# A change to a kernel

A Trainium2 kernel in raw Bass. Each change is traced through the code before it is run; then its result is given, and at the end why.

## The inputs

The reference program's inputs, by name, type and shape:

~~~text
x: float32 [3125, 128]
src: int32 [103125]
dst: int32 [103125]
edge_attr_64: float32 [103125, 64]
L0_gnn_W1: float32 [128, 128]
L0_gnn_b1: float32 [128]
L0_gnn_W2: float32 [128, 128]
L0_gnn_b2: float32 [128]
L1_gnn_W_in: float32 [128, 128]
L1_gnn_b_in: float32 [128]
L1_gnn_W_out: float32 [128, 128]
L1_gnn_b_out: float32 [128]
L1_gnn_w_ih: float32 [384, 256]
L1_gnn_w_hh: float32 [384, 128]
L1_gnn_b_ih: float32 [384]
L1_gnn_b_hh: float32 [384]
L2_gnn_u: float32 [64, 64]
L2_gnn_w1: float32 [256, 256]
L2_gnn_b1: float32 [256]
L2_gnn_w2: float32 [256, 256]
L2_gnn_b2: float32 [256]
L2_gnn_w3: float32 [256, 128]
L2_gnn_b3: float32 [128]
L3_gnn_Ws0: float32 [128, 256]
L3_gnn_Wn0: float32 [128, 256]
L3_gnn_b0: float32 [256]
L3_gnn_Ws1: float32 [256, 128]
L3_gnn_Wn1: float32 [256, 128]
L3_gnn_b1: float32 [128]
~~~

## The kernel

This version passes the check below. Parts that the changes do not touch are left out, as marked.

~~~python
from contextlib import ExitStack
import concourse.bass as bass
from concourse import mybir
F32 = mybir.dt.float32
F32R = mybir.dt.float32r
BF16 = mybir.dt.bfloat16
FP16 = mybir.dt.float16
U8 = mybir.dt.uint8
I32 = mybir.dt.int32
ALU = mybir.AluOpType
ACT = mybir.ActivationFunctionType
AX = mybir.AxisListType
N = 3125
E = 103125
D = 128
DE = 64
LO, HI = 125, 25
BW = 5
NBK = N // BW
# ... lines 20 to 29 left out
NE = N // EW
# ... lines 31 to 33 left out
EPP = E // LO
GE = 33
NG = E // GE
GP = EPP // GE
# ... lines 38 to 43 left out
CH = 392
NC = 8
NP = CH * NC
# ... lines 47 to 55 left out
assert LO * HI == N and EPP * LO == E and GP * GE == EPP and NBK * BW == N and NQ * QL == NBK and NE * EW == N and NGP * 2 - 1 == NE
def gnn_program(nc, x, src, dst, edge_attr, p, out):
    with ExitStack() as ctx:
        def sb(name, shape, dt):
            return ctx.enter_context(nc.sbuf_tensor(name, shape, dt))
        def sem(name):
            return ctx.enter_context(nc.semaphore(name))
# ... lines 63 to 65 left out
        rowb = sb("rowb", [D, NP], F32)
# ... lines 67 to 71 left out
        ident = sb("ident", [128, 128], F32)
# ... lines 73 to 77 left out
        tmp = sb("tmp", [D, 4, CH], F32)
        n_small = sb("n_small", [LO, 144], F32)
        dis_col = sb("dis_col", [LO, HI], F32)
        in_inv = sb("in_inv", [LO, HI], F32)
        out_inv = sb("out_inv", [LO, HI], F32)
        small = sb("small", [D, 16], F32)
        ones_bf = small[:, 11:12].bitcast(BF16)[:, 0:1]
        row_junk = tmp[:LO, :, :].rearrange("p a b -> p (a b)").bitcast(U8)[:, 0:NP]
        f_cur = sb("f_cur", [LO, 2, 2, D], F32R)
        dis_tmp = tmp[:LO, 3, 0:HI]
# ... lines 88 to 93 stand in the diff
        before = free[:, 0:GP * NS * 2].bitcast(BF16).rearrange("p (g b) -> p g b", g=GP)
        at_free = GP * NS * 2 + 700
        block_no = free[:, at_free:at_free + NS * 2].bitcast(FP16)
        last_dst = free[:, at_free + 2000:at_free + 2000 + GP * 4].bitcast(F32)
        unsorted = free[:, at_free + 4000:at_free + 4000 + EPP * 4].bitcast(F32)
        dst_i = free[:, at_free + 8000:at_free + 8000 + EPP * 4].bitcast(I32)
        dst_next = free[:, at_free + 12000:at_free + 12000 + EPP * 4].bitcast(I32)
        lists_i = f_hi[:, :, :].rearrange("p a b -> p (a b)").bitcast(I32)[:, 0:NQ * 2 * SLOTS]
# ... lines 102 to 111 left out
        rowb_bf = rowb[:, :].bitcast(BF16)
        tmp_f = tmp[:, :, :].rearrange("p a b -> p (a b)")
# ... lines 114 to 134 left out
        wt = {n: wl1[:, (i + 3) * D:(i + 4) * D] for i, n in enumerate(w_order)}
# ... lines 136 to 160 left out
        g_rows = tmp[:LO, 0, 0:2 * D]
        g_rows_r = f_cur[:, 0, :, :].rearrange("p a f -> p (a f)")
# ... lines 163 to 168 left out
        g_flag = small[0:1, 15:16].bitcast(I32)
        s = {n: sem(n) for n in (
            "edges_in x_in w_in const_made far_made tail_out table_out last_made starts_made idx_made pool_w dve_w act_w "
            "slots_clean list_made list_t list_kept lo_hot key_hot dst_hot unit_made unit_kept ea_made ea_kept deg_t "
            "deg_read raw_in raw_t raw_kept xt_made xt_kept f_hi_made f_lo_made nodes_made set_d_ready set_d_used "
            "set_a_ready set_a_used sum_kept fm_done fm_kept fm_more pre_made gate_h norm_t norm_var norm_sd norm_scale "
            "norm_za norm_zd norm_back xt_a xt_d g_redo row_made row_kept dis_ready in_ready out_ready row_counted "
            "pads_made y_made tile_conv tile_t tile_ev_a tile_ev_d f_cur_made rows_used tsum_kept gates_done gate_r gate_z "
# ... lines 177 to 188 stand in the diff
        def wait_stored(eng, k):
            eng.wait_ge(out_done[k % 3], 16 * (k // 3 + 1))
        class Count:
            def __init__(self):
                self.n = 0
            def next(self):
                self.n += 1
                return self.n
        def units_until(g):
            return sum(1 for u in UNITS if u[0] <= g)
# ... lines 199 to 202 left out
        def chunk(c):
            return slice(c * CH, (c + 1) * CH) if isinstance(c, int) else bass.ds(c * CH, CH)
# ... lines 205 to 218 left out
        GROUPS = [(g, min(4, HI - g)) for g in range(0, HI, 4)]
        NGR = len(GROUPS)
        NORM_BANK = ((2, 3, 4, 5, 6, 7, 2), (4, 5, 6, 4, 5, 6, 5), (5, 6, 7, 5, 6, 7, 2), (4, 5, 6, 7, 4, 5, 6))
        BACK_BANK = ((4, 5, 6, 7, 4, 5, 6), (7, 7, 7, 7, 7, 7, 7), (4, 5, 6, 7, 4, 5, 6))
        PARTS_OF = ((0, 3, 5, NGR), (0, 3, 5, NGR), (0, 3, 5, NGR), (0, 3, 5, NGR))
        ACT_SCALES = ((0, 1, 2, 3, 4, 5), (0, 1, 2), (3, 4), (0, 1, 2, 3, 4, 6))
        chunks_for = [-(-(g + n) * LO // CH) for g, n in GROUPS]
        def part_of(i, k):
            return max(p for p, first in enumerate(PARTS_OF[i][:-1]) if first <= k)
        def parts_until(i, part):
            return sum(len(b) - 1 for b in PARTS_OF[:i]) + part + 1
        def part_tiles(i, part):
            a, b = PARTS_OF[i][part], PARTS_OF[i][part + 1]
            return GROUPS[a][0], sum(GROUPS[b - 1])
        def n_place(i, part):
            g0, g1 = part_tiles(i, part)
            m = g1 - g0
            if i in (1, 2):
                two = 12 * (part % 2)
                return dict(stats=n_small[:, 0:6 * m].rearrange("p (h s) -> p h s", s=6), gap=in_inv[:, 0:m], sum=dis_col[:, 0:m],
                            var=n_small[:, 72:72 + m], sd=n_small[:, 84:84 + m],
                            scale=n_small[:, 96 + two:96 + two + m], shift=n_small[:, 120 + two:120 + two + m])
            whole = tmp[:LO, 3, :]
            places = {name: whole[:, (6 + j) * HI + g0:(6 + j) * HI + g1] for j, name in enumerate(("gap", "sum", "var", "sd", "scale", "shift"))}
            return dict(places, stats=whole[:, 6 * g0:6 * g1].rearrange("p (h s) -> p h s", s=6))
        def n_whole(name):
            j = ("gap", "sum", "var", "sd", "scale", "shift").index(name)
            return tmp[:LO, 3, (6 + j) * HI:(7 + j) * HI]
        def z_group(i, k):
            g, n = GROUPS[k]
# ... lines 249 to 256 left out
        def scaled_count(i, k):
            act_side = scaled_by_act(i, k)
            return sum(1 for a in range(i + 1) for b in range(NGR if a < i else k + 1) if scaled_by_act(a, b) == act_side)
# ... lines 260 to 263 left out
        def wait_back(eng, i, k):
            act_side = back_by_act(i, k)
            n = sum(1 for a in range(i + 1) for b in range(NGR if a < i else k + 1) if back_by_act(a, b) == act_side)
            eng.wait_ge(s["xt_a" if act_side else "xt_d"], n)
        def wait_back_all(eng, i, k=NGR - 1):
            for b in {k, max(k - 1, 0)}:
                wait_back(eng, i, b)
        def norm_columns(i, k, h):
            g, n = GROUPS[k]
            if i == 3 and n == 4:
                return wa[:, g * LO + h:(g + n) * LO:4]
            return wa[:, (g + h) * LO:(g + h + 1) * LO]
# ... lines 276 to 281 stand in the diff
        def rows_of_out(k):
            g, n = GROUPS[k]
            return out[g * LO:(g + n) * LO, :].rearrange("(p q) f -> p (q f)", q=n)
        def l2_hidden(st, c, m):
            return tmp[:, 2 * (c % 2) + m, :] if st else wb[:, chunk(2 * (c % 2) + m)]
# ... lines 287 to 292 stand in the diff
        def general_sources(pool, k, taken, after):
            source, target = GENERAL[k]
            with pool.If(taken):
                for name, value in after:
                    pool.wait_ge(s[name], value)
                nc.gpsimd.iota(node_no, pattern=[[1, NP]], base=0, channel_multiplier=0,
                               allow_small_or_imprecise_dtypes=True).then_inc(s["g_table_made"], 1)
                if isinstance(source, str):
                    nc.gpsimd.memset(g_rows[:, 0:D], 1.0).then_inc(s["g_table_made"], 1)
                else:
                    for part, f in enumerate((f_hi, f_lo)):
# ... lines 304 to 308 left out
                with pool.Fori(0, EPP) as j:
                    pool.wait_ge(s["g_used"], j + (EPP * k + 1))
                    pool.dma_start(g_key_i, target.rearrange("(p e) -> p e", p=LO)[:, bass.ds(j, 1)]).then_inc(g_loaded[k], 16)
                    if source == "attr":
                        pool.dma_start(g_rows[:, 0:DE],
                                       edge_attr.rearrange("(p e) f -> p (e f)", p=LO)[:, bass.ds(j * DE, DE)]).then_inc(g_rows_in[k], 16)
                    elif source != "ones":
                        pool.dma_start(g_idx, source.rearrange("(p e) -> p e", p=LO)[:, bass.ds(j, 1)]).then_inc(g_loaded[k], 16)
                        pool.wait_ge(g_loaded[k], j * 32 + 32)
                        pool.nop().then_inc(s["g_idx_seen"], 1)
                        nc.gpsimd.indirect_dma_start(g_rows, None, feat_d,
                                                     bass.IndirectOffsetOnAxis(g_idx, 0)).then_inc(g_rows_in[k], 16)
                pool.wait_ge(s["g_kept"], k + 1)
        def general_one_hots(dve, k, taken, keep):
            step = 16 if isinstance(GENERAL[k][0], str) else 32
            with dve.If(taken):
                dve.wait_ge(s["g_table_made"], 2 * k + 2)
                with dve.Fori(0, EPP) as j:
                    dve.wait_ge(g_loaded[k], j * step + step)
                    dve.wait_ge(s["g_used"], j + (EPP * k + 1))
                    nc.vector.tensor_copy(g_key, g_key_i).then_inc(s["g_key_made"], 1)
                    dve.wait_ge(s["g_key_made"], j + (EPP * k + 1))
# ... lines 331 to 337 stand in the diff
                last.then_inc(s["g_kept"], 1)
                dve.wait_ge(s["g_kept"], k + 1)
        def general_products(pe, k, taken, after):
            source = GENERAL[k][0]
            kind, rows = (F32, g_rows) if isinstance(source, str) else (F32R, g_rows_r)
            rows_of = {"attr": [slice(0, DE + 1)], "ones": [slice(0, D)]}.get(source if isinstance(source, str) else "", [slice(0, D), slice(D, 2 * D)])
            def column(j, first=False, final=False):
                pe.wait_ge(s["g_hot"], j + (EPP * k + 1))
# ... lines 346 to 352 stand in the diff
                                                start=first and i == 0, stop=final and i == len(rows_of) - 1)
                last.then_inc(s["g_used"], 1)
            with pe.If(taken):
                pe.wait_ge(s["g_table_made"], 2 * k + 2)
                for name, value in after:
                    pe.wait_ge(s[name], value)
                column(0, first=True)
                with pe.Fori(1, EPP - 1) as j:
                    column(j)
                column(EPP - 1, final=True)
# ... lines 363 to 367 left out
        def _(sp):
            sp.dma_start(dst_i[0:112, :], dst[0:112 * EPP].rearrange("(p e) -> p e", e=EPP)).then_inc(s["edges_in"], 16)
            sp.dma_start(dst_i[112:LO, :], dst[112 * EPP:E].rearrange("(p e) -> p e", e=EPP)).then_inc(s["edges_in"], 16)
            for k, ids in enumerate((dst, src)):
                for g0, g1 in ((0, BULK), (BULK, DIRECT)):
                    sp.dma_start(lists_d[g0:g1, k * SLOTS:(k + 1) * SLOTS],
                                 bass.AP(ids.tensor, GE * g0, ap=[[GE, g1 - g0], [1, SLOTS]])).then_inc(s["table_out"], 16)
            sp.wait_ge(s["starts_made"], 1)
            sp.wait_ge(s["slots_clean"], 1)
            for e in range(NE):
# ... lines 378 to 380 left out
                sp.dma_start(ea_in[e % RE][:, :, 0:DE], edge_attr[bass.ds(first, ECAP), :].rearrange("(p j) c -> p j c", j=TE)).then_inc(ea_ready[e % RE], 16)
                if e % 2 == 0:
                    sp.dma_start(dst_e[:, e % RE, :], dst[bass.ds(first, ECAP)].rearrange("(p j) -> p j", j=TE)).then_inc(dst_ready[e % RE], 16)
# ... lines 384 to 393 left out
                if e == X_FROM:
                    sp.wait_ge(s["fold_kept"], 2)
                if e >= X_FROM and (e - X_FROM) % 3 == 0 and (e - X_FROM) // 3 < HI:
                    h = (e - X_FROM) // 3
                    sp.dma_start(wa[:LO, h * D:(h + 1) * D], x[h * LO:(h + 1) * LO, :]).then_inc(s["x_in"], 16)
            taken = flag_of(sp)
            with sp.If(taken):
                sp.wait_ge(s["g_kept"], 1)
# ... lines 402 to 407 stand in the diff
            sp.dma_start(l2w1u, p["L2_gnn_w1"][D + DE:256, :]).then_inc(s["l2w_in"], 16)
            sp.dma_start(l2w3, p["L2_gnn_w3"].rearrange("(k p) n -> p k n", k=2)).then_inc(s["l2w_in"], 16)
            sp.wait_ge(s["gates_done"], 4 * NC - 2)
            sp.dma_start(l2w2, p["L2_gnn_w2"].rearrange("(k p) n -> p k n", k=2)).then_inc(s["l2w_in"], 16)
            sp.wait_ge(s["l2_y"], NC)
            sp.dma_start(ws0, p["L3_gnn_Ws0"]).then_inc(s["l3w_in"], 16)
            sp.dma_start(wn0, p["L3_gnn_Wn0"]).then_inc(s["l3w_in"], 16)
            sp.dma_start(ws1, p["L3_gnn_Ws1"].rearrange("(k p) n -> p k n", k=2)).then_inc(s["l3w_in"], 16)
            sp.dma_start(wn1, p["L3_gnn_Wn1"].rearrange("(k p) n -> p k n", k=2)).then_inc(s["l3w_in"], 16)
            for k, (g, n) in enumerate(GROUPS):
# ... lines 418 to 421 left out
            with sp.If(taken):
                sp.wait_ge(s["g_redo"], R_NODES + 8)
                for k, (g, n) in enumerate(GROUPS):
                    sp.dma_start(rows_of_out(k), wb[:LO, g * D:(g + n) * D]).then_inc(s["deg_again"], 16)
                sp.wait_ge(s["deg_again"], 39 + 16 * NGR)
        @block.gpsimd
        def _(pool):
# ... lines 429 to 431 left out
            nc.gpsimd.memset(ident[:, :], 0.0).then_inc(s["pool_w"], 1)
            nc.gpsimd.memset(ident_bf[:, :], 0.0).then_inc(s["pool_w"], 1)
            pool.wait_ge(s["pool_w"], 2)
            for m in (ident, ident_bf):
# ... lines 436 to 440 left out
            nc.gpsimd.memset(eaT[:, N:NP], 0.0).then_inc(s["pad_made"], 1)
# ... lines 442 to 453 left out
            for q in range(NQ):
                pool.wait_ge(s["idx_made"], q + 1)
                nc.gpsimd.indirect_dma_start(lists_i[:, q * 2 * SLOTS:(q + 1) * 2 * SLOTS], None, lists_d,
                                             bass.IndirectOffsetOnAxis(list_idx[:QL, q:q + 1], 0)).then_inc(list_in[q], 16)
            pool.wait_ge(s["flag_part"], 1)
            nc.gpsimd.memset(counts[:, :, N:NP], 0).then_inc(s["pad_made"], 1)
# ... lines 460 to 462 left out
            for k, c in enumerate((C_BIN, C_BOUT)):
# ... lines 464 to 468 left out
            for q in range(2):
                general_sources(pool, 1 + q, taken, [("sum_kept", NC * (q + 1)), ("row_counted", NC * (q + 1) + 1 - q), ("f_hi_made", NGR * (q + 1)), ("f_lo_made", NGR * (q + 1))])
            general_sources(pool, 3, taken, [("sum_kept", NC * 3), ("row_counted", HI)])
            pool.wait_ge(s["f_lo_made"], 3 * NGR)
            pool.wait_ge(s["f_hi_made"], 3 * NGR)
            def current(n, h, j):
                pool.wait_ge(s["rows_used"], n)
                for part, f in enumerate((f_hi, f_lo)):
                    tile = f[:, bass.ds(j, 1), :] if not isinstance(j, int) else f[:, j:j + 1, :]
# ... lines 478 to 487 left out
            for q in (3, 4):
                general_sources(pool, 3 + q, taken, [("sum_kept", NC * (q + 1)), ("f_hi_made", NGR * (q + 1)), ("f_lo_made", NGR * (q + 1))])
        @block.scalar
        def _(act):
            def col_load(c, ap, n):
                act.dma_start(cols[0:ap.shape[0] // n, c:c + n], ap.rearrange("(k p) -> p k", k=n)).then_inc(s["w_in"], 16)
            for k, ids in enumerate((dst, src)):
# ... lines 495 to 498 left out
            act.dma_start(dst_next[0:112, :], dst[1:112 * EPP + 1].rearrange("(p e) -> p e", e=EPP)).then_inc(s["next_in"], 16)
            act.dma_start(dst_next[112:LO - 1, :], dst[112 * EPP + 1:E - EPP + 1].rearrange("(p e) -> p e", e=EPP)).then_inc(s["next_in"], 16)
            act.dma_start(dst_next[LO - 1:LO, 0:EPP - 1], dst[E - EPP + 1:E].rearrange("(p e) -> p e", p=1)).then_inc(s["next_in"], 16)
            act.dma_start(dst_next[LO - 1:LO, EPP - 1:EPP], dst[E - 1:E].rearrange("(p e) -> p e", p=1)).then_inc(s["next_in"], 16)
            act.wait_ge(s["tail_out"], 64)
            for k in range(2):
                act.dma_start(lists_d[DIRECT:TROWS, k * SLOTS:(k + 1) * SLOTS],
                              bass.AP(tail_d.tensor, k * TAILP, ap=[[GE, TROWS - DIRECT], [1, SLOTS]])).then_inc(s["table_out"], 16)
# ... lines 507 to 521 left out
            nc.scalar.activation(small[:, 10:11], mean_w[:, :], ACT.Copy).then_inc(s["act_w"], 1)
            def keep_lists(q):
                for k, kept in enumerate((lo_list, key_list)):
                    act.wait_ge(s["list_t"], 2 * q + 2)
                    nc.scalar.activation(kept[:, q * QL:(q + 1) * QL, :],
                                         bank[7][:, :].bitcast(BF16)[:, k * 256:(k + 1) * 256].rearrange("p (j c) -> p c j", j=2)[:, 0:QL, :],
                                         ACT.Copy).then_inc(s["list_kept"], 1)
            def odd_list(e):
                first = act.value_load(starts_i[0:1, e:e + 1])
                act.dma_start(dst_e[:, e % RE, :], dst[bass.ds(first, ECAP)].rearrange("(p j) -> p j", j=TE)).then_inc(dst_ready[e % RE], 16)
            def keep_weights(step):
                if step < 3:
                    n = 4 if step < 2 else 1
                    act.wait_ge(s["raw_t"], step + 1)
                    nc.scalar.activation(wl1[:, (3 + 4 * step) * D:(3 + 4 * step + n) * D], bank[7][:, 0:n * D], ACT.Copy).then_inc(s["raw_kept"], 1)
                elif step == 3:
                    act.wait_ge(s["fold_made"], 1)
                    nc.scalar.activation(bias_f, bank[7][bias_rows, 0:3 * D], ACT.Copy).then_inc(s["bias_kept"], 1)
                else:
                    g, n = ((0, 4), (4, 2))[step - 4]
                    act.wait_ge(s["fold_made"], step - 2)
                    nc.scalar.activation(wl1[:, (3 + g) * D:(3 + g + n) * D], bank[7][:, 0:n * D], ACT.Copy).then_inc(s["fold_kept"], 1)
# ... lines 544 to 548 left out
            for g in range(NGP):
                for u, (ug, i, n) in enumerate(UNITS):
# ... lines 551 to 554 left out
                    nc.scalar.activation(counts[:, :, d0:d0 + n * BW],
                                         bank[u % UB][:LO, 0:n * BK].rearrange("p (d h) -> p h d", h=HI), ACT.Copy).then_inc(s["unit_kept"], 1)
# ... lines 557 to 560 left out
                nc.scalar.activation(eaT[0:DE + 1, 2 * g * EW:(2 * g + ne) * EW], bank[5 + g % 2][0:DE + 1, 0:ne * EW], ACT.Copy).then_inc(s["ea_kept"], 1)
# ... lines 562 to 568 left out
            nc.scalar.activation(dis_tmp[:, :], in_inv[:, :], ACT.Sqrt).then_inc(s["sqrt_made"], 1)
            taken = flag_of(act)
            with act.If(taken):
                act.wait_ge(s["in_ready"], 2)
                nc.scalar.activation(dis_tmp[:, :], in_inv[:, :], ACT.Sqrt).then_inc(s["sqrt_made"], 1)
            def first_high(k):
                g, n = GROUPS[k]
                act.wait_ge(s["nodes_made"], k + 1)
                nc.scalar.activation(f_hi[:, g:g + n, :], xs[:, g:g + n, :], ACT.Copy).then_inc(s["f_hi_made"], 1)
            def keep_x(i):
# ... lines 579 to 588 stand in the diff
                                     accum_out=out_inv[:, row]).then_inc(s["row_counted"], 1)
            def widen_set(q, pair, h, u, counting=True):
                c = pair * 2 + h
                m = h * 2 + u // 2
                act.wait_ge(s["set_a_used"], pair * 4 + (16 * q + m + 1))
                nc.scalar.activation(set_buffer(u, m), counts[:, SETS[u][0]:sum(SETS[u]), chunk(c)], ACT.Copy).then_inc(s["set_a_ready"], 1)
                if q < 3 and u == 3 and counting:
                    count_leaving(c + NC * q)
# ... lines 597 to 602 left out
            def upper_halves(i):
                for k, (g, n) in enumerate(GROUPS):
                    act.wait_ge(s["nodes_made"], (1, 2)[i == 4] * NGR + k + 1)
                    nc.scalar.activation(f_hi[:, g:g + n, :], bank[4 + k % 4][:LO, 0:n * D].rearrange("p (h f) -> p h f", h=n),
                                         ACT.Copy).then_inc(s["f_hi_made"], 1)
# ... lines 608 to 611 left out
            def scaled(i, k):
                g, n = GROUPS[k]
# ... lines 614 to 622 left out
            def keep_back(i, k):
                g, n = GROUPS[k]
                act.wait_ge(s["norm_back"], NGR * i + k + 1)
                nc.scalar.activation(xT[:, g * LO:(g + n) * LO], bank[BACK_BANK[i][k]][:, 0:n * LO], ACT.Copy).then_inc(s["xt_a"], 1)
            def high_part(i, k):
                g, n = GROUPS[k]
                wait_scaled(act, i, k)
                nc.scalar.activation(f_hi[:, g:g + n, :], z_group(i, k), ACT.Copy).then_inc(s["f_hi_made"], 1)
            act.wait_ge(s["pad_made"], 2)
            for k in range(3):
                first_high(k)
            widen_set(0, 0, 0, 1)
            for k in (3, 4):
                first_high(k)
# ... lines 637 to 646 stand in the diff
                if n:
                    act.wait_ge(s["row_counted"], n)
                count_leaving(r)
            for c in range(2, NC):
                widen_set(0, c // 2, c % 2, 1)
                widen_set(0, c // 2, c % 2, 3)
            act.wait_ge(s["w_in"], 14 * 16)
            for c in range(NC):
# ... lines 655 to 690 left out
            def keep_rows(half, j, par):
                for g in range(3):
                    n = t_group(half, g)[1]
                    act.wait_ge(s["tile_t"], t_done_count(half, j, g))
                    nc.scalar.activation(stage[:, t_row(par, g):t_row(par, g) + n * LO].rearrange("p (h l) -> p h l", h=n),
                                         t_bank(g, n), ACT.Copy).then_inc(s["tile_ev_a"], 1)
            for half in range(2):
                keep_rows(half, 0, 0)
                with act.Fori(0, HI // 2) as t:
                    keep_rows(half, t * 2 + 1, 1)
# ... lines 701 to 707 stand in the diff
                act.wait_ge(s["gates_done"], 4 * c + 1)
                if c >= 1:
                    act.wait_ge(s["gate_y"], c)
                nc.scalar.activation(tmp[:, 0, :], bank[0][:, 0:CH], ACT.Sigmoid, bias=cols[:, C_BR:C_BR + 1]).then_inc(s["gate_r"], 1)
                act.wait_ge(s["gates_done"], 4 * c + 2)
                nc.scalar.activation(tmp[:, 1, :], bank[1][:, 0:CH], ACT.Sigmoid, bias=cols[:, C_BZ:C_BZ + 1]).then_inc(s["gate_z"], 1)
                if c == 6:
                    scaled(1, 0)
# ... lines 716 to 720 left out
                nc.scalar.activation(tmp[:, 3, :], tmp[:, 2, :], ACT.Tanh, bias=cols[:, C_BIH + 2:C_BIH + 3]).then_inc(s["gate_n"], 1)
# ... lines 722 to 790 left out
        def _(dve):
# ... lines 792 to 812 left out
            dve.wait_ge(s["next_in"], 64)
# ... lines 814 to 869 left out
            nc.vector.memset(rowb[:, N:NP], 0.0).then_inc(s["pads_made"], 1)
            nc.vector.memset(xT[:, N:NP], 0.0).then_inc(s["pads_made"], 1)
            def conv(q, pair, off, u):
                m = off * 3 + u // 2
                dve.wait_ge(s["set_d_used"], pair * 6 + (24 * q + m + 1))
                nc.vector.tensor_copy(set_buffer(u, m), counts[:, SETS[u][0]:sum(SETS[u]), chunk(pair * 2 + off)]).then_inc(s["set_d_ready"], 1)
# ... lines 876 to 885 left out
            nc.vector.tensor_scalar(dis_col[:, :], deg, 1.0, None, ALU.min).then_inc(s["deg_read"], 1)
# ... lines 887 to 890 left out
            with dve.If(taken):
                dve.wait_ge(s["deg_again"], 32)
                dve.wait_ge(s["sqrt_made"], 1)
                nc.vector.tensor_scalar(in_inv[:, :], dis_col[:, :], 1.0, None, ALU.max).then_inc(s["deg_again"], 1)
                dve.wait_ge(s["deg_again"], 33)
                nc.vector.reciprocal(in_inv[:, :], in_inv[:, :]).then_inc(s["in_ready"], 1)
                nc.vector.tensor_scalar(dis_col[:, :], dis_col[:, :], 1.0, None, ALU.min).then_inc(s["deg_again"], 1)
                nc.vector.tensor_copy(set_buffer(0, 0), counts[:, SETS[0][0]:sum(SETS[0]), chunk(0)]).then_inc(s["deg_again"], 1)
                dve.wait_ge(s["deg_again"], 35)
                dve.wait_ge(s["sqrt_made"], 2)
            dve.wait_ge(s["deg_read"], 1)
            dve.wait_ge(s["sqrt_made"], 1)
            nc.vector.tensor_tensor(dis_col[:, :], dis_col[:, :], dis_tmp[:, :], ALU.mult).then_inc(s["dis_ready"], 1)
            dve.wait_ge(s["dis_ready"], 1)
            dve.wait_ge(s["x_in"], 16 * HI)
            def by_degree(k):
                g, n = GROUPS[k]
                nc.vector.tensor_tensor(xs[:, g:g + n, :], xn[:, g:g + n, :],
                                        dis_col[:, g:g + n].rearrange("p (h a) -> p h a", a=1).to_broadcast([LO, n, D]),
                                        ALU.mult).then_inc(s["nodes_made"], 1)
            def first_low(k):
                g, n = GROUPS[k]
# ... lines 913 to 930 left out
            def neighbour_sum(q, dest, more=None, then=None, unrolled=False, first_last=True, squared=False, early=None):
                def keep(pair, off):
                    c = pair * 2 + off
                    if squared:
                        nc.vector.tensor_tensor(rowb[:, chunk(c)], rowb[:, chunk(c)], rowb[:, chunk(c)], ALU.mult).then_inc(s["rowb_sq"], 1)
# ... lines 936 to 938 left out
                    nc.vector.tensor_tensor(kept, bank[off][:, 0:CH], rowb[:, chunk(c)], ALU.mult).then_inc(s["sum_kept"], 1)
                def body(pair, last):
                    for h in range(2):
                        if first_last or h or not isinstance(pair, int) or pair:
# ... lines 943 to 963 left out
            def lower_halves(i):
                for k, (g, n) in enumerate(GROUPS):
                    dve.wait_ge(s["f_hi_made"], i * NGR + k + 1)
                    nc.vector.tensor_tensor(f_lo[:, g:g + n, :], bank[4 + k % 4][:LO, 0:n * D].rearrange("p (h f) -> p h f", h=n),
                                            f_hi[:, g:g + n, :].bitcast(F32), ALU.subtract).then_inc(s["f_lo_made"], 1)
            def statistics(i, k):
                g, n = GROUPS[k]
                part = part_of(i, k)
                o = g - part_tiles(i, part)[0]
                dve.wait_ge(s["norm_t"], NGR * i + k + 1)
# ... lines 974 to 977 left out
            def variances(i, part):
# ... lines 979 to 982 left out
                nc.vector.tensor_tensor(n["sum"], even, odd, ALU.add)
# ... lines 984 to 988 left out
            def scales(i, part):
# ... lines 990 to 993 left out
                nc.vector.scalar_tensor_tensor(n["shift"], n["sum"], -0.5, n["scale"], ALU.mult, ALU.mult).then_inc(s["norm_scale"], 1)
            def scaled(i, k):
                g, n = GROUPS[k]
# ... lines 997 to 1005 left out
            def keep_back(i, k):
                g, n = GROUPS[k]
                dve.wait_ge(s["norm_back"], NGR * i + k + 1)
                nc.vector.tensor_copy(xT[:, g * LO:(g + n) * LO], bank[BACK_BANK[i][k]][:, 0:n * LO]).then_inc(s["xt_d"], 1)
            def low_part(i, q, k):
                g, n = GROUPS[k]
                dve.wait_ge(s["f_hi_made"], q * NGR + k + 1)
                nc.vector.tensor_tensor(f_lo[:, g:g + n, :], z_group(i, k), f_hi[:, g:g + n, :].bitcast(F32), ALU.subtract).then_inc(s["f_lo_made"], 1)
            def sum_times_factor(k, dest):
# ... lines 1015 to 1022 stand in the diff
                    dve.wait_ge(s["const_made"], 6)
                    for m, a in ((C_MIN, BIAS_AT), (C_MOUT, BIAS_AT + PARTS)):
                        nc.vector.tensor_reduce(cols[:, m:m + 1], ident[:, a:a + PARTS], AX.X, ALU.add)
                    nc.vector.tensor_reduce(cols[:, C_MID:C_MID + 1], ident[:, BIAS_AT:BIAS_AT + 2 * PARTS].rearrange("p (k n) -> p k n", k=2)[:, :, 1:3], AX.XY, ALU.add)
                    nc.vector.tensor_reduce(cols[:, C_LOW:C_LOW + 1], ident[:, BIAS_AT + 2:BIAS_AT + 2 * PARTS:PARTS], AX.X, ALU.add).then_inc(s["masks_made"], 1)
                if c in (2, 3):
                    dve.wait_ge(s["bias_kept"], 1)
                    dve.wait_ge(s["masks_made"], 1)
# ... lines 1031 to 1038 left out
            for c in range(NC):
                dve.wait_ge(s["fm_kept"], c + 1)
                nc.vector.tensor_tensor(wa[:, chunk(c)], wa[:, chunk(c)], rowb[:, chunk(c)], ALU.mult).then_inc(s["fm_more"], 1)
# ... lines 1042 to 1045 left out
            def general_with_input(c):
                nc.vector.tensor_tensor(wb[:, chunk(c)], bank[c][:, 0:CH], rowb[:, chunk(c)], ALU.mult).then_inc(s["g_redo"], 1)
# ... lines 1048 to 1060 left out
            def input_added(c):
                nc.vector.scalar_tensor_tensor(wa[:, chunk(c)], tmp[:, 2, :], cols[:, C_B2:C_B2 + 1], xT[:, chunk(c)], ALU.add, ALU.add).then_inc(s["y_made"], 1)
            neighbour_sum(1, lambda c: tmp[:, 2, :], input_added, 2, unrolled=True, early=first_norm)
            general_one_hots(dve, 2, taken, general_with_input)
            with dve.If(taken):
                nc.vector.tensor_copy(set_buffer(0, 0), counts[:, SETS[0][0]:sum(SETS[0]), chunk(0)]).then_inc(s["g_redo"], 1)
                dve.wait_ge(s["g_redo"], R_TILES)
                wait_scaled(dve, 0, 3)
                all_stats = tmp[:LO, 3, 0:6 * 20].rearrange("p (h s) -> p h s", s=6)
                gap, total, var, sd, scale, shift = (n_whole(name)[:, 0:20] for name in ("gap", "sum", "var", "sd", "scale", "shift"))
                for k, (g, n) in enumerate(GROUPS[0:5]):
# ... lines 1072 to 1088 left out
                for k, (g, n) in enumerate(GROUPS[0:4]):
# ... lines 1090 to 1120 left out
            nc.vector.tensor_scalar(edge_rows, rowb[bias_rows, :], cols[bias_rows, C_MIN:C_MIN + 1], None, ALU.mult).then_inc(s["edges_marked"], 1)
            for k in (1, 3, 5):
                keep_back(0, k)
            dve.wait_ge(s["norm_back"], NGR)
# ... lines 1125 to 1127 left out
            def tile_conv(half, j, par):
                hi0 = THALF[half][0]
                n = 12 + half
                at_j = slice(j * LO, j * LO + LO + 1) if isinstance(j, int) else bass.ds(j * LO, LO + 1)
# ... lines 1132 to 1145 left out
            for half in range(2):
                if half:
                    dve.wait_ge(s["tile_t"], t_done_count(0, HI - 1, 2))
                tile_conv(half, 0, 0)
                tile_conv(half, 1, 1)
                keep_rows(half, 0, 0)
                with dve.Fori(0, HI // 2 - 1) as t:
                    advance(half, t * 2 + 1, 1)
                    advance(half, t * 2 + 2, 0)
                advance(half, HI - 2, 1)
                keep_rows(half, HI - 1, 0)
# ... lines 1157 to 1163 stand in the diff
                for g, o in enumerate(spans_of):
                    last = nc.vector.tensor_tensor(wb[:, o], bank[g][:, 0:o.stop - o.start], wb[:, o], ALU.mult)
                last.then_inc(s["tsum_kept"], 1)
            nc.vector.memset(wb[:, N:NP], 0.0).then_inc(s["tsum_kept"], 1)
            general_one_hots(dve, 4, taken, lambda c: nc.vector.tensor_copy(wb[:, chunk(c)], bank[c][:, 0:CH]))
            with dve.If(taken):
                nc.vector.tensor_scalar(edge_rows, rowb[bias_rows, :], cols[bias_rows, C_MIN:C_MIN + 1], None, ALU.mult).then_inc(s["deg_again"], 1)
                dve.wait_ge(s["deg_again"], 36)
# ... lines 1172 to 1181 left out
            for c in range(NC):
                dve.wait_ge(s["gates_done"], 4 * c + 3)
                dve.wait_ge(s["gate_r"], c + 1)
                nc.vector.scalar_tensor_tensor(tmp[:, 2, :], bank[3][:, 0:CH], cols[:, C_BHH + 2:C_BHH + 3], tmp[:, 0, :], ALU.add, ALU.mult).then_inc(s["gate_h"], 1)
# ... lines 1186 to 1197 left out
                nc.vector.tensor_tensor(tmp[:, 2, :], tmp[:, 2, :], bank[2][:, 0:CH], ALU.add).then_inc(s["gate_t"], 1)
                dve.wait_ge(s["gate_n"], c + 1)
                dve.wait_ge(s["gate_z"], c + 1)
                nc.vector.tensor_tensor(tmp[:, 0, :], xT[:, chunk(c)], tmp[:, 3, :], ALU.subtract).then_inc(s["dve_w"], 1)
                dve.wait_ge(s["dve_w"], landed.next())
                nc.vector.tensor_tensor(tmp[:, 0, :], tmp[:, 0, :], tmp[:, 1, :], ALU.mult).then_inc(s["dve_w"], 1)
                dve.wait_ge(s["dve_w"], landed.next())
                nc.vector.tensor_tensor(tmp[:, 0, :], tmp[:, 0, :], tmp[:, 3, :], ALU.add).then_inc(s["dve_w"], 1)
                dve.wait_ge(s["dve_w"], landed.next())
                nc.vector.tensor_tensor(wa[:, chunk(c)], tmp[:, 0, :], xT[:, chunk(c)], ALU.add).then_inc(s["gate_y"], 1)
# ... lines 1208 to 1270 left out
            def general_with_state(c):
                nc.vector.tensor_tensor(wa[:, chunk(c)], bank[c][:, 0:CH], rowb[:, chunk(c)], ALU.mult).then_inc(s["g_redo"], 1)
# ... lines 1273 to 1289 left out
            def result(c):
                nc.vector.tensor_tensor(wa[:, chunk(c)], wa[:, chunk(c)], tmp[:, 1 + c % 2, :], ALU.add).then_inc(s["y_made"], 1)
            neighbour_sum(4, lambda c: tmp[:, 1 + c % 2, :], result, unrolled=True, early=own_part)
# ... lines 1293 to 1298 left out
            with dve.If(taken):
# ... lines 1300 to 1303 left out
                all_stats = tmp[:LO, 3, 0:6 * HI].rearrange("p (h s) -> p h s", s=6)
                for k, (g, n) in enumerate(GROUPS):
# ... lines 1306 to 1311 left out
                nc.vector.tensor_tensor(n_whole("sum"), even, odd, ALU.add)
# ... lines 1313 to 1320 left out
                nc.vector.scalar_tensor_tensor(n_whole("shift"), n_whole("sum"), -0.5, n_whole("scale"), ALU.mult, ALU.mult).then_inc(s["g_redo"], 1)
                dve.wait_ge(s["g_redo"], R_NODES + 7)
                for k, (g, n) in enumerate(GROUPS):
# ... lines 1324 to 1328 left out
        def _(pe):
# ... lines 1330 to 1351 left out
            def weights(step):
                if step < 3:
# ... lines 1354 to 1358 left out
                    for i in range(n):
                        last = nc.tensor.transpose(bank[7][:, i * D:(i + 1) * D], raw[:, 2 + 4 * step + i, :], ident[:, :])
# ... lines 1361 to 1376 left out
            def degrees(a, b):
                if a == 0:
                    pe.wait_ge(s["fold_kept"], 2)
                for h in range(a, b):
                    last = nc.tensor.transpose(bank[7][:LO, h:h + 1], eaT[DE:DE + 1, h * LO:(h + 1) * LO], ident[DE:DE + 1, DE:DE + 1])
                return last
            transpose_lists(0)
            for g in range(NGP):
# ... lines 1385 to 1387 left out
                for u, (ug, i, n) in enumerate(UNITS):
# ... lines 1389 to 1401 left out
                for k, e in enumerate(edge_blocks(g)):
# ... lines 1403 to 1417 left out
            general_products(pe, 0, taken, [("fold_kept", 2), ("bias_kept", 1), ("deg_read", 1)])
            def x_group(i):
                g, n = GROUPS[i]
                for h in range(n):
                    last = nc.tensor.transpose(bank[2 + i % 6][:, h * LO:(h + 1) * LO], xn[:, g + h, :], ident[:LO, :LO])
                last.then_inc(s["xt_made"], 1)
            pe.wait_ge(s["x_in"], 16 * HI)
            for i in range(NGR - 1):
# ... lines 1426 to 1431 stand in the diff
                        m = h * 3 + u // 2
                        pe.wait_ge(s["set_d_ready"], t * 6 + (24 * q + m + 1))
                    else:
                        m = h * 2 + u // 2
                        pe.wait_ge(s["set_a_ready"], t * 4 + (16 * q + m + 1))
                    if h == 0:
                        pe.wait_ge(s["f_lo_made"], q * NGR + (first + n - 1) // 4 + 1)
                    if u == 0:
                        wait_bank(q, t, h)
                    if u == 3 and between is not None:
                        between(t * 2 + h)
                    rhs = set_buffer(u, m)
                    for k in range(n):
                        mm(bank[h][:, 0:CH], f_hi[:, first + k, :], rhs[:, k, :], start=(first + k == 0), stop=False)
                        last = mm(bank[h][:, 0:CH], f_lo[:, first + k, :], rhs[:, k, :], start=False, stop=(first + k == HI - 1))
                    last.then_inc(s["set_a_used"] if u % 2 else s["set_d_used"], 1)
            def neighbour_sum(q):
                with pe.Fori(0, NC // 2) as t:
                    for h in range(2):
                        sum_chunk(q, t, h)
# ... lines 1452 to 1457 left out
            def node_tiles(i, emit):
                for k, (g, n) in enumerate(GROUPS):
                    if k >= 4:
                        pe.wait_ge(s["f_lo_made"], i * NGR + k - 3)
                    for h in range(n):
                        last = emit(bank[4 + k % 4][:LO, h * D:(h + 1) * D], slice((g + h) * LO, (g + h + 1) * LO))
                    last.then_inc(s["nodes_made"], 1)
            def spread(bnk, col, n):
# ... lines 1466 to 1483 stand in the diff
                earlier = [b for b in range(k) if NORM_BANK[i][b] == NORM_BANK[i][k]]
                if earlier:
                    wait_scaled(pe, i, earlier[-1])
                for h in range(n):
                    last = nc.tensor.transpose(bank[NORM_BANK[i][k]][:LO, h * D:(h + 1) * D], norm_columns(i, k, h), ident[:, :])
                last.then_inc(s["norm_t"], 1)
            def back_group(i, k):
                g, n = GROUPS[k]
                wait_scaled(pe, i, k)
                if i == 1 and k == 0:
                    pe.wait_ge(s["bu_made"], 1)
                earlier = [b for b in range(k) if BACK_BANK[i][b] == BACK_BANK[i][k]]
                if earlier:
                    wait_back(pe, i, earlier[-1])
                for h in range(n):
                    last = nc.tensor.transpose(bank[BACK_BANK[i][k]][:, h * LO:(h + 1) * LO], z_group(i, k)[:, h, :], ident[:LO, :LO])
# ... lines 1500 to 1506 stand in the diff
                if c < 2:
                    pe.wait_ge(s["sum_kept"], NC)
                if c >= 2:
                    pe.wait_ge(s["fm_kept"], c - 1)
                mm(bank[c % 2][:, 0:CH], wt["L0_gnn_W1"], wb[:, chunk(c)], start=True, stop=True).then_inc(s["fm_done"], 1)
            pe.wait_ge(s["fm_more"], NC)
            node_tiles(1, lambda o, n: mm(o, wa[:, n], wt["L0_gnn_W2"], start=True, stop=True))
            def transposed_values(c):
# ... lines 1515 to 1517 left out
            for c in range(NC):
                sum_chunk(1, c // 2, c % 2, transposed_values)
            general_products(pe, 2, taken, [("sum_kept", 2 * NC), ("norm_scale", 2), ("norm_za", scaled_count(0, 3))])
            with pe.If(taken):
                pe.wait_ge(s["g_redo"], NC + 1)
                for k, (g, n) in enumerate(GROUPS[0:5]):
                    for h in range(n):
                        last = nc.tensor.transpose(bank[NORM_BANK[0][k]][:LO, h * D:(h + 1) * D], norm_columns(0, k, h), ident[:, :])
# ... lines 1526 to 1531 left out
            for k in range(NGR):
                back_group(0, k)
            wait_back_all(pe, 0)
            pe.wait_ge(s["f_lo_made"], 3 * NGR)
# ... lines 1536 to 1558 left out
            for half in range(2):
# ... lines 1560 to 1570 left out
                for g in range(THALF[half][1]):
                    hi, n = t_group(half, g)
                    spread(out_row[g], out_inv[:, hi:hi + n], n).then_inc(s["row_made"], 1)
# ... lines 1574 to 1663 left out
            for k in range(NGR):
                back_group(2, k)
            pe.wait_ge(s["l3w_in"], 64)
            for c in range(NC):
                pe.wait_ge(s["sum_kept"], 4 * NC)
                wait_back_all(pe, 2, min(((c + 1) * CH - 1) // (4 * LO), NGR - 1))
# ... lines 1670 to 1692 left out
            for c in range(NC):
                sum_chunk(4, c // 2, c % 2, between)
# ... lines 1695 to 1697 left out
            with pe.If(taken):
# ... lines 1699 to 1701 left out
                for k, (g, n) in enumerate(GROUPS):
                    for h in range(n):
                        last = nc.tensor.transpose(bank[k][:LO, h * D:(h + 1) * D], norm_columns(3, k, h), ident[:, :])
# ... lines 1705 to 1710 left out
def kernel(**inputs):
# ... lines 1712 to 1717 left out
    for name in _INS:
        a = _np.ascontiguousarray(inputs[name])
        arrays[f"in_{name}"] = a
        args[name] = nc.dram_tensor(f"in_{name}", a.shape, _mybir.dt.from_np(a.dtype), kind="ExternalInput").ap()
    out = nc.dram_tensor("out", (N, D), F32, kind="ExternalOutput").ap()
# ... lines 1723 to 1725 left out
~~~

## The check

Each version is built for the chip and then run in the instruction-level simulator with its race detector on. The run must end, and the outputs must be finite and agree with the reference within bounds. A version can fail by a data race, a semaphore race, a deadlock, NaN or inf, wrong values, a read of memory that it has not written, or a refusal by the build. The simulator fills memory that was never written with NaN and refuses most reads of bytes that still belong to an earlier tile.

## Change 1, to the kernel above

~~~diff
--- before.py
+++ after.py
@@ -88,6 +88,7 @@
         bank = [ctx.enter_context(nc.psum_tensor(f"bank{i}", [128, 512], F32)) for i in range(8)]
         feat_d = nc.dram_tensor("feat_d", [N, 2 * D], F32).ap()
         deg_d = nc.dram_tensor("deg_d", [NP], F32).ap()
+        row_d = nc.dram_tensor("row_d", [N], F32).ap()
         lists_d = nc.dram_tensor("lists_d", [TROWS, 2 * SLOTS], I32).ap()
         tail_d = nc.dram_tensor("tail_d", [2, TAILP], I32).ap()
         free = counts[:, :, :].rearrange("p a b -> p (a b)")
@@ -177,12 +178,12 @@
             "gate_t gate_n gate_y l2w_in l2_bias l2_h1 l2_a1 l2_h2 l2_a2 l2_y l3_h l3_hk l3_y pad_made l3w_in rowb_sq "
             "bias_w_made bias_kept bias_split fold_made fold_kept masks_made edges_marked ind_made l2_b1 l2_b2 bu_made "
             "flag_part flag_made g_table_made g_key_made g_hot g_used g_kept deg_again g_idx_seen before_made before_summed "
-            "next_in sqrt_made"
+            "next_in sqrt_made row_out g_rounded"
         ).split()}
         g_loaded = [sem(f"g_loaded{k}") for k in range(8)]
-        g_rounded = [sem(f"g_rounded{k}") for k in range(8)]
         g_rows_in = [sem(f"g_rows_in{k}") for k in range(8)]
         out_done = [sem(f"out_done{b}") for b in range(3)]
+        row_in = [sem(f"row_in{k}") for k in range(2)]
         list_in = [sem(f"list_in{q}") for q in range(NQ)]
         dst_ready = [sem(f"dst_ready{r}") for r in range(RE)]
         ea_ready = [sem(f"ea_ready{r}") for r in range(RE)]
@@ -276,6 +277,8 @@
         R_TILES = NC + 1 + 5
         deg = bank[7][:LO, 0:HI]
         xn = wa[:LO, :].rearrange("p (h f) -> p h f", h=HI)
+        row_turned = tmp[:HI, 2, 0:LO]
+        ROW_PIECES = ((0, 2 * CH), (2 * CH, N))
         xs = wb[:LO, :].rearrange("p (h f) -> p h f", h=HI)
         R_SUMS = R_TILES + 8 + NC
         R_NODES = R_SUMS + 2 * NC + NGR
@@ -287,6 +290,8 @@
         ctx.enter_context(nc.allow_non_contiguous_dma(reason="columns of biases and of per-node counts: a few KB"))
         block = ctx.enter_context(nc.Block())
         GENERAL = (("attr", dst), (src, dst), (src, dst), (src, dst), ("ones", src), (dst, src), (src, dst), (src, dst))
+        def rounded_before(k):
+            return sum(1 for source, target in GENERAL[:k] if not isinstance(source, str))
         def flag_of(eng):
             eng.wait_ge(s["flag_made"], 2)
             return eng.value_load(g_flag, min_val=0, max_val=1)
@@ -331,7 +336,7 @@
                     nc.vector.tensor_scalar(one_hot, node_no.bitcast(F32), g_key, None, ALU.is_equal).then_inc(s["g_hot"], 1)
                     if step == 32:
                         dve.wait_ge(g_rows_in[k], j * 16 + 48)
-                        nc.vector.tensor_copy(g_rows_r, g_rows).then_inc(g_rounded[k], 1)
+                        nc.vector.tensor_copy(g_rows_r, g_rows).then_inc(s["g_rounded"], 1)
                 dve.wait_ge(s["g_used"], EPP * (k + 1) + 1)
                 for c in range(NC):
                     last = keep(c)
@@ -346,7 +351,7 @@
                 if source == "attr":
                     pe.wait_ge(g_rows_in[k], j * 16 + 16)
                 elif source != "ones":
-                    pe.wait_ge(g_rounded[k], j + 1)
+                    pe.wait_ge(s["g_rounded"], j + (EPP * rounded_before(k) + 1))
                 for i, f in enumerate(rows_of):
                     for c in range(NC):
                         last = nc.tensor.matmul(bank[c][0:f.stop - f.start, 0:CH], rows[:, f], one_hot[:, chunk(c)].bitcast(kind),
@@ -402,6 +407,11 @@
                 sp.dma_start(deg_d.rearrange("(a n) -> a n", a=1), eaT[DE:DE + 1, :]).then_inc(s["deg_again"], 16)
                 sp.wait_ge(s["deg_again"], 16)
                 sp.dma_start(dis_col[:, :], deg_d[0:N].rearrange("(h l) -> l h", l=LO)).then_inc(s["deg_again"], 16)
+            sp.wait_ge(s["row_kept"], 1)
+            sp.dma_start(row_d.rearrange("(h l) -> h l", l=LO), row_turned).then_inc(s["row_out"], 16)
+            sp.wait_ge(s["row_out"], 16)
+            for k, (a, b) in enumerate(ROW_PIECES):
+                sp.dma_start(rowb[:, a:b], bass.AP(row_d.tensor, a, ap=[[0, D], [1, b - a]])).then_inc(row_in[k], 16)
             sp.wait_ge(s["y_made"], NC)
             sp.dma_start(l2w1x, p["L2_gnn_w1"][0:D, :]).then_inc(s["l2w_in"], 16)
             sp.dma_start(l2w1a, p["L2_gnn_w1"][D:D + DE, :]).then_inc(s["l2w_in"], 16)
@@ -579,10 +589,6 @@
                 g, n = GROUPS[i]
                 act.wait_ge(s["xt_made"], i + 1)
                 nc.scalar.activation(xT[:, g * LO:(g + n) * LO], bank[2 + i % 6][:, 0:n * LO], ACT.Copy).then_inc(s["xt_kept"], 1)
-            def keep_row(k):
-                g, n = GROUPS[k]
-                act.wait_ge(s["row_made"], k + 1)
-                nc.scalar.activation(rowb[:, g * LO:(g + n) * LO], bank[3 + k % 5][:, 0:n * LO], ACT.Copy).then_inc(s["row_kept"], 1)
             def count_leaving(r):
                 row = slice(r, r + 1) if isinstance(r, int) else bass.ds(r, 1)
                 nc.scalar.activation(row_junk, counts[:, row, :].rearrange("p a n -> p (a n)"), ACT.Copy,
@@ -637,10 +643,10 @@
             widen_set(0, 0, 0, 3, False)
             for k in (5, 6):
                 first_high(k)
+            act.wait_ge(s["row_made"], 1)
+            nc.scalar.activation(row_turned, bank[1][:HI, 0:LO], ACT.Copy).then_inc(s["row_kept"], 1)
             for i in range(NGR):
                 keep_x(i)
-            for k in range(NGR):
-                keep_row(k)
             widen_set(0, 0, 1, 1, False)
             widen_set(0, 0, 1, 3, False)
             for n, r in enumerate((HI - 1, 0, 1)):
@@ -701,7 +707,7 @@
                     keep_rows(half, t * 2 + 2, 0)
                 for g in range(THALF[half][1]):
                     hi, n = t_group(half, g)
-                    act.wait_ge(s["row_made"], NGR + 3 * half + g + 1)
+                    act.wait_ge(s["row_made"], 1 + 3 * half + g + 1)
                     nc.scalar.activation(wb[:, hi * LO:(hi + n) * LO], out_row[g][:, 0:n * LO], ACT.Copy).then_inc(s["row_kept"], 1)
             nc.scalar.activation(small[:, 1:2], mean_w[:, :], ACT.Sigmoid)
             for c in range(NC):
@@ -1015,8 +1021,9 @@
                 general_one_hots(dve, k, taken,
                                  lambda c: nc.vector.tensor_tensor(dest[:, chunk(c)], bank[c][:, 0:CH], rowb[:, chunk(c)], ALU.mult))
             def row_there(c):
+                if c % 2 == 0 and c < 4:
+                    dve.wait_ge(row_in[c // 2], 16)
                 if c == 0:
-                    dve.wait_ge(s["row_kept"], NGR)
                     dve.wait_ge(s["pads_made"], 2)
             def masks_and_biases(c):
                 if c == 0:
@@ -1157,7 +1164,7 @@
                 dve.wait_ge(s["rows_used"], HI * (half + 1) + 2)
                 spans_of = [slice(hi * LO, (hi + n) * LO) for hi, n in (t_group(half, g) for g in range(THALF[half][1]))]
                 for g, o in enumerate(spans_of):
-                    dve.wait_ge(s["row_kept"], NGR + 3 * half + g + 1)
+                    dve.wait_ge(s["row_kept"], 1 + 3 * half + g + 1)
                     nc.vector.scalar_tensor_tensor(edge_rows[:, o], wb[bias_rows, o], cols[bias_rows, C_MOUT:C_MOUT + 1],
                                                    edge_rows[:, o], ALU.mult, ALU.add).then_inc(s["edges_marked"], 1)
                 dve.wait_ge(s["edges_marked"], 4 + 4 * half)
@@ -1426,6 +1433,8 @@
                 if i == 5:
                     pe.wait_ge(s["deg_read"], 1)
                 x_group(i)
+            pe.wait_ge(s["dis_ready"], 1)
+            nc.tensor.transpose(bank[1][:HI, 0:LO], dis_col[:, :], ident[:LO, :LO]).then_inc(s["row_made"], 1)
             def sum_chunk(q, t, h, between=None):
                 for u, (first, n) in enumerate(SETS):
                     if u % 2 == 0:
@@ -1466,18 +1475,10 @@
                 for h in range(n):
                     last = mm(bnk[:, h * LO:(h + 1) * LO], col[:, h:h + 1].to_broadcast([LO, D]), ident[:LO, :LO], start=True, stop=True)
                 return last
-            def x_and_row(c):
-                if c:
-                    return
-                pe.wait_ge(s["xt_kept"], 1)
-                x_group(NGR - 1)
-                pe.wait_ge(s["dis_ready"], 1)
-                for k, (g, n) in enumerate(GROUPS):
-                    if k < 5:
-                        pe.wait_ge(s["xt_kept"], k + 2)
-                    else:
-                        pe.wait_ge(s["row_kept"], k - 4)
-                    spread(bank[3 + k % 5], dis_col[:, g:g + n], n).then_inc(s["row_made"], 1)
+            def last_x(c):
+                if c == 0:
+                    pe.wait_ge(s["xt_kept"], 1)
+                    x_group(NGR - 1)
             def node_group(i, k, name, value):
                 g, n = GROUPS[k]
                 pe.wait_ge(s[name], value)
@@ -1500,7 +1501,9 @@
                 last.then_inc(s["norm_back"], 1)
             pe.wait_ge(s["w_in"], 14 * 16)
             for c in range(NC):
-                sum_chunk(0, c // 2, c % 2, x_and_row)
+                if c == 1:
+                    pe.wait_ge(s["row_kept"], 1)
+                sum_chunk(0, c // 2, c % 2, last_x)
             general_products(pe, 1, taken, [("sum_kept", NC)])
             for c in range(NC):
                 pe.wait_ge(s["sum_kept"], c + 1 if c < NC - 2 else NC)
~~~

### Trace

1. The hunks in order.
   - `row_d`: a new DRAM tensor of 3125 F32.
   - Semaphores: eight `g_rounded[k]` become one; `row_out` and two `row_in` are added. Net change is 8 removed, 4 added.
   - `row_turned = tmp[:HI, 2, 0:LO]` and `ROW_PIECES` = (0, 784), (784, 3125).
   - `rounded_before(k)`, with the DVE increment and the PE wait on `g_rounded`.
   - SP: store `row_turned` to `row_d`, then two broadcast loads into `rowb`.
   - ACT: `keep_row` is removed; one copy goes from `bank[1]` to `row_turned`. A later `row_made` base changes from NGR (7) to 1.
   - DVE: `row_there` waits on `row_in`; a later `row_kept` base changes from 7 to 1.
   - PE: a transpose of `dis_col` into `bank[1]`; `x_and_row` shrinks to `last_x`; a `row_kept` wait at c = 1.

2. `g_rounded` counts. The string sources are k = 0 and 4, so `rounded_before` is 0, 825, 1650 for k = 1, 2, 3 and 2475, 3300, 4125 for k = 5, 6, 7.
   - DVE adds one per trip only under `step == 32`, which holds for the same k. With k = 1, j = 0 PE waits for 1; at j = 400, 401; at j = 824, 825. With k = 2, j = 0 it waits for 826, which only the first trip of k = 2 supplies.
   - All passes run under the same flag. `dve.wait_ge(s["g_used"], j + (EPP * k + 1))` keeps DVE at most one column ahead, so no increment is early or ambiguous.

3. Is the layout of the row right? Formerly `spread` put `dis_col[l, h]` at column h·125 + l on all partitions. Now the transpose gives `bank[1][h, l] = dis_col[l, h]` in [25, 125].
   - The view `"(h l) -> h l"` with l = 125 stores it at h·125 + l. The source `[[0, D], [1, b - a]]` repeats it over 128 partitions.
   - 784 + 2341 = 3125 elements, so all of `rowb[:, 0:N]` is written; the pad N:NP still comes from the memset with `pads_made`.
   - The operands are legal: an F32 transpose with K = 125 and `ident[:LO, :LO]`, an ACT read of PSUM at F32, and SBUF/DRAM transfers. The Trainium skill's DMA page lets a source repeat elements.

4. Is the DRAM read ordered after the store? `sp.wait_ge(s["row_out"], 16)` waits for the full count of the only increment before either load is issued. That page names this wait as the ordering required; queue order alone would not do. Each `row_in[k]` has one DMA, so 16 is unambiguous.

5. Does `row_turned` overlap something live in `tmp`?
   - `row_junk` is 3136 bytes from the start, which is 784 floats, exactly rows 0 and 1 of 392. `row_turned` starts at byte 3136, and `dis_tmp` is in row 3.
   - `count_leaving` can therefore write `row_junk` while SP reads row 2.
   - Could a set buffer lie in row 2? `set_buffer(u, m)` does not take q, and pass 1 writes `tmp[:, 2, :]` as its sum destination while the set buffers are live, so it does not lie there.
   - Printed DVE writers of row 2 come after DVE has met `row_in`, which implies `row_out` and so a finished read.

6. Is `bank[1]` free for the transpose?
   - `x_group(0..5)` uses banks 2 to 7. Earlier users of `bank[1]` include the unit products read by ACT. PE now waits for `dis_ready`; DVE issues that after `sqrt_made`, an ACT instruction behind the last unit copies in ACT's strict FIFO.
   - On the taken branch, pass 0's DVE reads precede `dis_ready` too, behind `dve.wait_ge(s["g_kept"], k + 1)`.
   - The next writer is `sum_chunk` at c = 1. `if c == 1: pe.wait_ge(s["row_kept"], 1)` stands before it, and ACT raises that on finishing its read. Chunk 0 writes `bank[0]` and `last_x` writes `bank[2]`, so there is no bank collision.

7. Which waits left with `x_and_row`? The `xt_kept` waits up to 6 guarded banks 3 to 7.
   - The following writers there include `general_products(pe, 1, ...)` after `sum_kept` NC, and `node_tiles(1, ...)` after `fm_more`.
   - `sum_kept` = 8 needs the ACT widenings of chunk 7, issued after all `keep_x`. Those copies have finished, since ACT is FIFO.
   - `bank[2]` keeps its own `xt_kept` 1 wait for `x_group(6)`.

8. Can the new ACT wait deadlock?
   - ACT reaches `row_made` 1 after `first_high` 0..6 and the two widenings for chunk 0. PE reaches its transpose after `x_in`, `deg_read` and `dis_ready`, none of which needs ACT beyond `sqrt_made`.
   - ACT then does `keep_x(0..6)`. The seventh needs `x_group(6)`, issued by PE at u = 3 of chunk 0. Its set waits are met by ACT's early widenings and DVE's `conv`, and `f_lo_made` by DVE after `first_high`. `xt_kept` 1 comes from `keep_x(0)`.
   - PE's c = 1 wait is already met by the earlier `row_kept`.
   - SP blocks on `row_kept` before `y_made`, the wait it would block on anyway. DVE's chunk 0 needs `row_in[0]`, which comes from SP without needing DVE past `dis_ready`. No cycle appears.

9. Are the `rowb` accesses ordered?
   - Old contents (`rowb_bf`): SP's write follows ACT, PE and DVE through `row_kept`, `row_made`, `dis_ready`. Uses by PE, DVE or ACT in the counting phase precede these. Its users are left out, so this check reaches only that far.
   - New reads: c = 0 waits for `row_in[0]`, covering chunks 0 and 1 (columns 0 to 783); c = 2 waits for `row_in[1]`, covering chunks 2 to 7. Later DVE readers and the `squared` writes follow on the same engine.
   - Does `c % 2` meet a register? The call to `row_there` is left out. PE runs pass 0 over `range(NC)`, and the neighbouring `masks_and_biases` tests `c in (2, 3)`, which fits integers.

10. Later counts. `row_made` is 1 after the transpose, and the half loops wait for 1 + 3·half + g + 1: 2 for the first group, 5 for the first of half 1. `row_kept` waits follow the same rule with one ACT increment each. A wait with the old base in an unprinted line would hang; no printed one remains.
    - `dis_col` is next overwritten as statistics space in later norms, after DVE has met `row_in`, hence after the transpose.

11. Weighing. Every printed new access is ordered and every count agrees. The riskiest new access is the reuse of `bank[1]` by chunk 1 after ACT's copy, closed by `pe.wait_ge(s["row_kept"], 1)`; next is the read of `row_d`, closed by the `row_out` wait. What remains open is in unprinted lines: early tenants of `tmp` row 2 and any stray wait with the old base. The forecast is a pass.

Verdict before the run: it passes the check (chance of passing: 83 in 100).

### Result

The version passed the check. It also gave the right result on a Trainium2 chip.

## Why change 1 passed

A near version failed with a data race:

~~~text
RaceCondition: Single-core race (core 0)
WRITE(tmp) without proper synchronization with prior op READ(tmp) that updates row_out to 16, but this WRITE only waited on row_out >= 0. The prior op is SDMA packets on HWDGE queue of SP (qSPDynamicHW) engines 0,1,2,3,4 (#227 on engine 0).
Prior Instruction I-1296 :  SP DMACopy wait:S[row_kept]>=1 out=[dt.float32@row_d_set:[[125, 25], [1, 125]]] in=[dt.float32@tmp_set+392:[[1568, 25], [1, 125]]] queue=qSPDynamicHW mode=Copy oob_is_err=True cce_op=AluOpType.bypass single_packet=False ant_dge_precooked=True  update:S[row_out]+=16
[cut]
~~~

From that version to this one:

~~~diff
--- before.py
+++ after.py
@@ -278,5 +278,5 @@
         deg = bank[7][:LO, 0:HI]
         xn = wa[:LO, :].rearrange("p (h f) -> p h f", h=HI)
-        row_turned = tmp[:HI, 1, 0:LO]
+        row_turned = tmp[:HI, 2, 0:LO]
         ROW_PIECES = ((0, 2 * CH), (2 * CH, N))
         xs = wb[:LO, :].rearrange("p (h f) -> p h f", h=HI)
~~~

The change could most easily have broken at the scratch that SP's DMA reads. `row_turned` is filled by ACT, and the DMA that copies it into `row_d` waits only for `row_kept`. ACT then goes straight on through `keep_x` and `widen_set` to `count_leaving`, and no printed ACT line there waits for `row_out`.

`count_leaving` writes `row_junk`: NP = 3136 one-byte elements from the start of `tmp`. A row of `tmp` is CH = 392 floats, or 1568 bytes, so `row_junk` fills exactly rows 0 and 1 on 125 partitions. `row_turned = tmp[:HI, 2, 0:LO]` starts at byte 3136, one past its end, and `dis_tmp` is in row 3. The address alone keeps the two apart.

The near version used row 1. Its message shows the DMA reading `tmp_set+392`, which is float 392, the start of row 1, and a later WRITE of `tmp` that had waited only for `row_out >= 0`. The writer's name is cut; it is likely ACT's `count_leaving`. The printed later writes of row 2, such as pass 1's `tmp[:, 2, :]`, come after DVE has waited for `row_in`, which SP's loads raise only after `row_out` reaches 16.

The deciding rule is from the message and the code: an engine's write to bytes that a DMA still reads must wait for that DMA's completion.

The trace in hindsight. The forecast was right. Step 5 decided it: it measured `row_junk` as rows 0 and 1, put `row_turned` at byte 3136, and noted that ACT can write `row_junk` while SP reads row 2. The near run confirms that this boundary is the sensitive one, although step 11 named another access as the riskiest.

Step 2 is false where it says "`rounded_before` is 0, 825, 1650 for k = 1, 2, 3 and 2475, 3300, 4125": the function returns 0, 1, 2 and 3, 4, 5, and those figures are its products with EPP = 825. The waits drawn from them are right.

Step 8 is false where it says that `row_in[0]` comes from SP "without needing DVE past `dis_ready`". ACT's copy that raises `row_kept` stands behind `first_high` 0 to 6, which wait for `nodes_made` up to 7, and DVE raises that in `by_degree` after `dis_ready`. The run ended, so this longer chain closes no cycle.

Step 6's earlier users of `bank[1]` (`UB` is not printed), step 9's old `rowb` contents and step 11's early tenants of row 2 rested on left-out lines. The pass settles these for the simulated run.

To carry over. When a scratch region becomes the source of a DMA, work out in bytes every view of that buffer, junk outputs under another dtype included, and check that each later writer either misses those bytes or waits for the DMA's completion.
